# A change to a kernel

A Trainium2 kernel in raw Bass. Each change is traced through the code before it is run; then its result is given, and at the end why.

## The inputs

From the reference program:

~~~python
kernel_name = 'mk_lm_tower_d1_tok_ids768_r4_5d402c'
~~~

The reference program's inputs, by name, type and shape:

~~~text
x: int32 [2, 1024]
mask_BS_f1_0: float32 [2, 1024]
L0_tok_W3: float32 [64, 5, 3]
L0_tok_W5: float32 [64, 5, 5]
L0_tok_W7: float32 [64, 5, 7]
L0_tok_ln_gamma: float32 [192]
L0_tok_ln_beta: float32 [192]
L0_attn_qkv_w: float32 [2304, 192]
L0_attn_qkv_b: float32 [2304]
L0_attn_proj_w: float32 [192, 768]
L0_attn_proj_b: float32 [192]
L0_ffn_gumbel_weights: float32 [3]
L0_ffn_n1l_g: float32 [192]
L0_ffn_n1l_b: float32 [192]
L0_ffn_n1s_g: float32 [192]
L0_ffn_n1s_b: float32 [192]
L0_ffn_w_qkv: float32 [192, 576]
L0_ffn_w_proj: float32 [192, 192]
L0_ffn_b_proj: float32 [192]
L0_ffn_n2l_g: float32 [192]
L0_ffn_n2l_b: float32 [192]
L0_ffn_n2s_g: float32 [192]
L0_ffn_n2s_b: float32 [192]
L0_ffn_w_fc1: float32 [192, 768]
L0_ffn_b_fc1: float32 [768]
L0_ffn_w_fc2: float32 [768, 192]
L0_ffn_b_fc2: float32 [192]
~~~

## The kernel

This version passes the check below. Parts that the changes do not touch are left out, as marked.

~~~python
from contextlib import ExitStack
import concourse.bass as bass
from concourse import mybir
F32 = mybir.dt.float32
F32R = mybir.dt.float32r
BF16 = mybir.dt.bfloat16
I32 = mybir.dt.int32
ALU = mybir.AluOpType
ACT = mybir.ActivationFunctionType
AX = mybir.AxisListType
P = 128
B = 2
S = 1024
N = B * S
C = 192
CH = C - P
TB = N // P
KB = S // P
HALF = S // 2
H = 12
D1 = 64
D2 = 16
PAIRS = H // 2
MROW = 96
KC = MROW + 2
CONV_ROWS = 99
# ... lines 27 to 30 left out
NROT = 3
NP = 4
def tower(nc, a, out):
    with ExitStack() as ctx:
        def sb(name, shape, dt=F32):
            return ctx.enter_context(nc.sbuf_tensor(name, shape, dt))
        def sem(name):
            return ctx.enter_context(nc.semaphore(name))
        PS = ctx.enter_context(nc.psum_tensor("PS", [P, 8, HALF], F32))
# ... lines 40 to 42 left out
        HT = sb("HT", [P, TB, C])
        XAh = sb("XAh", [P, N], F32R)
        XAl = sb("XAl", [P, N], F32R)
        XC = sb("XC", [P, N], F32R)
        BIG = sb("BIG", [P, 12288])
        QK = sb("QK", [P, 8 * S], F32R)
        PA = sb("PA", [P, 6 * S])
        TQ = sb("TQ", [P, S])
        HH = sb("HH", [P, S], F32R)
        LL = sb("LL", [P, S], F32R)
        V1 = sb("V1", [P, B, KB, P])
        WRAW = sb("WRAW", [P, 2, 3, P])
        WH = sb("WH", [P, 2, 3, P], F32R)
        WL = sb("WL", [P, 2, 3, P], F32R)
        WP1 = sb("WP1", [P, 2, PAIRS, C])
        WP2 = sb("WP2", [MROW, B, 2, C])
        MZ = sb("MZ", [P, 2, KB, P], BF16)
        MC = sb("MC", [P, 2, KB])
        DEN = sb("DEN", [P, HALF])
        REC = sb("REC", [P, HALF])
        ORAW = sb("ORAW", [P, HALF])
# ... lines 64 to 73 stand in the diff
        qks = sb("qks", [P, 1])
        bvc = sb("bvc", [P, PAIRS])
        maskc = sb("maskc", [P, TB])
# ... lines 77 to 79 left out
        rows = sb("rows", [P, 5, C])
        bias1 = sb("bias1", [P, C])
        bias2 = sb("bias2", [P, B, C])
        biasM = sb("biasM", [P, B, C])
# ... lines 84 to 87 left out
        def q2_of(u):
            return QK[:, (4 + u % 2) * S:(5 + u % 2) * S]
        def k2_of(u):
            return QK[:, (6 + u % 2) * S:(7 + u % 2) * S]
# ... lines 92 to 95 left out
        def prob(i):
            return PA[:, (i % NP) * S:(i % NP + 1) * S]
        def psum_of(u):
            return PA[:, (NP + u % 2) * S:(NP + 1 + u % 2) * S]
        OT = BIG[:, :].rearrange("p (b h x n) -> p b h x n", b=B, h=PAIRS, x=2)
        Y = BIG[:, 0:TB * C].rearrange("p (t c) -> p t c", t=TB)
        NT = BIG[:, TB * C:TB * C + TB * 2 * P].rearrange("p (t c) -> p t c", t=TB)
        V2W = D2 + 1
        V2 = BIG[:, 6144:6144 + B * KB * H * V2W].rearrange("p (b t h d) -> p b t h d", b=B, t=KB, h=H)
        O2S = [BIG[:, 9600 + 256 * i:9856 + 256 * i] for i in range(2)]
        HB = BIG[:, 3072:3072 + 3 * FB * HALF].rearrange("p (e m n) -> p e m n", e=3, m=FB)
        V2S = V1[:, 0, :, :].rearrange("p a b -> p (a b)")[:, 0:3 * KB * V2W].rearrange("p (u t d) -> p u t d", u=3, t=KB)
        O2U = [x[0:MROW, :].bitcast(F32).rearrange("p (g n) -> p g n", g=2) for x in (XAh, XAl)]
        R2 = [x.rearrange("p (b n) -> p b n", b=B) for x in (XC[0:MROW, :].bitcast(F32), BIG[0:MROW, 7168:9216])]
        O2 = BIG[0:MROW, 3072:3072 + 4 * S].rearrange("p (g b n) -> p g b n", g=2, b=B)
# ... lines 111 to 113 left out
        W2R = BIG[:, 9408:9408 + 6 * C]
        W2h = QK[:, 6 * S:6 * S + 6 * C]
        W2l = [QK[:, 6 * S + 6 * C:6 * S + 9 * C], WL[:, :, :, :].rearrange("p a b c -> p (a b c)")[:, 0:3 * C]]
# ... lines 117 to 123 stand in the diff
        RD = nc.dram_tensor("RD", [2, B, H // 2, S], F32, kind="Internal").ap()
        phase_done = sem("phase_done")
        loads = sem("loads")
        dve_step = sem("dve_step")
        act_step = sem("act_step")
        pool_step = sem("pool_step")
        consts = sem("consts")
# ... lines 131 to 136 stand in the diff
        xt_high = sem("xt_high")
        xt_t = sem("xt_t")
        xt_low = sem("xt_low")
# ... lines 140 to 144 left out
        rowmax = sem("rowmax")
# ... lines 146 to 148 left out
        rot_done = sem("rot_done")
        pv_done = sem("pv_done")
        psum_step = sem("psum_step")
        o_copied = sem("o_copied")
        rec_done = sem("rec_done")
        ot_done = sem("ot_done")
# ... lines 155 to 158 left out
        proj_ready = sem("proj_ready")
        proj_used = sem("proj_used")
# ... lines 161 to 179 left out
        def barrier(eng, name):
            nphase[name] = nphase.get(name, 0) + 1
# ... lines 182 to 187 stand in the diff
        def unit_tiles(j, var):
            t = []
# ... lines 190 to 207 left out
        START = [PRO, PRO + BODY0 - BODY, PRO + BODY0 + (PAIRS - 2) * BODY]
        tile_no = [{key_of(t): START[var] + n for n, t in enumerate(t for j in range(4) for t in unit_tiles(j, var))}
                   for var in (FIRST, MID, LAST)]
        R1 = START[LAST] + len(tile_no[LAST])
# ... lines 212 to 219 left out
        VBLK = [range(0, 3), range(3, 6), range(6, 8)]
# ... lines 221 to 224 left out
        def _(sp):
            for dst, src in [(PA[0:CONV_ROWS, 0:N].bitcast(I32), a["windows"]), (PA[0:CONV_ROWS, N:N + C], a["convw"]),
                             (vocab[:, :], a["vocab"]), (maskc[:, :], a["mask"]), (identF[:, :], a["ident"]),
                             (gcols[:, :, :, :, :].rearrange("p a b c d -> p (a b c d)"), a["gcols"]),
                             (qks[:, :], a["qks"]), (bvc[:, :], a["bvc"]), (b1c[:, :], a["b1c"]),
                             (WP1[:, :, :, :].rearrange("p a b c -> p (a b c)"), a["wp1"]),
                             (WP2[:, 0, :, :].rearrange("p b c -> p (b c)"), a["wp2"]),
# ... lines 232 to 239 stand in the diff
                sp.wait_ge(ll_done, nth)
                mb, mc = moved_b[k % 2], moved_c[k % 2]
                for dst, src, sem_ in [(q_of(k)[0:D1], HH[0:D1], mb), (q_of(k)[D1:P], LL[0:D1], mb),
                                       (k_of(k)[0:D1], HH[D1:P], mb), (k_of(k)[D1:P], HH[D1:P], mb),
                                       (q2_of(k)[0:D1], HH[0:D1], mc), (k2_of(k)[0:D1], LL[D1:P], mc)]:
                    sp.dma_start(dst.bitcast(F32), src.bitcast(F32)).then_inc(sem_, 16)
# ... lines 246 to 260 left out
                    move(j, nth)
            body1(0, FIRST)
# ... lines 263 to 272 stand in the diff
                for part in range(2):
                    sp.dma_start(k3_of(k)[2 * D2 * part:2 * D2 * part + 2 * D2].bitcast(F32),
                                 KD[b, h, D2 * part:D2 * part + D2].unsqueeze(0).broadcast_to([2, D2, S]))\
                        .then_inc(loaded3[k % 3], 16)
            for n, (m, b) in enumerate(M2):
                sp.wait_ge(q2_high, 2 * n + 2)
                sp.wait_ge(q2_low, 2 * n + 2)
                dst = (QD if m < 2 else KD)[b, 6 * (m % 2):6 * (m % 2) + 6]
                sp.dma_start(dst[:, 0:D2, :], HS[n % 2][0:MROW].bitcast(F32)).then_inc(q2_stored[n % 2], 16)
# ... lines 282 to 333 left out
            for i in range(2):
                sp.wait_ge(o2_stored[i], 64 * (H + 1))
            gather(1, 3, 6)
            sums(1)
            sp.dma_start(PA[:, 4 * FB * C:4 * FB * C + 2 * F], a["wfc1"]).then_inc(w_loaded, 16)
            sp.wait_ge(w_loaded, 32)
# ... lines 340 to 347 stand in the diff
            sp.wait_ge(stored, 16 * TB)
            barrier(sp, "sp")
        @block.gpsimd
        def _(pool):
            nc.gpsimd.memset(ones[:, :], 1.0).then_inc(consts, 1)
            nc.gpsimd.memset(MZ[:, :, :, :], 0.0).then_inc(consts, 1)
            pool.wait_ge(loads, 16 * 13)
            nc.gpsimd.tensor_scalar(WP2[:, 1, :, :], WP2[:, 0, :, :], gw[0:MROW, 0:1], None, ALU.mult).then_inc(pool_step, 1)
            nc.gpsimd.tensor_scalar(bias2[:, 1, :], rows[:, 3, :], gw[:, 0:1], None, ALU.mult).then_inc(pool_step, 1)
# ... lines 357 to 364 stand in the diff
                    u = 4 * p + j
                    for i in range(1, KB):
                        pool.wait_ge(rot_done, number(var, p, (j, "C", 1, i)) + 1)
                        if i == 1:
                            pool.wait_ge(rec_done, 4 * u + 4)
                            nc.gpsimd.tensor_tensor(psum_of(j), prob(0), prob(1), ALU.add).then_inc(psum_step, 1)
                        else:
                            pool.wait_ge(psum_step, NP + 7 * u + i - 1)
                            nc.gpsimd.tensor_tensor(psum_of(j), prob(i), psum_of(j), ALU.add).then_inc(psum_step, 1)
            body1(0, FIRST)
# ... lines 375 to 392 stand in the diff
                stage_v(u % 2, u // 2, u)
            def body2(it, last):
# ... lines 395 to 400 left out
            body2(H // 3 - 1, True)
            pool.wait_ge(w_loaded, 48)
            w = PA[:, 0:FB * C]
# ... lines 404 to 411 stand in the diff
            act.wait_ge(loads, 16 * 13)
            for t in range(TB):
# ... lines 414 to 439 stand in the diff
            def t_half(k, hh, hcol, n):
                take(n)
                nc.scalar.activation(TQ[:, HALF * hh:HALF * hh + HALF], rotT[k % NROT], ACT.Identity,
                                     scale=qks[:, 0:1], bias=qkbs[:, hcol:hcol + 1]).then_inc(rot_done, 1)
            def v_tile(k, b, part, n):
                take(n)
                blk = VBLK[part]
                nc.scalar.activation(V1[:, b, blk[0]:blk[-1] + 1, :].rearrange("p t d -> p (t d)"),
                                     rotT[k % NROT][:, 0:P * len(blk)], ACT.Copy).then_inc(rot_done, 1)
# ... lines 449 to 489 left out
            def copy_o(u):
                act.wait_ge(pv_done, NP + KB * (u + 1))
                act.wait_ge(ot_done, 2 * u + 2)
                nc.scalar.activation(ORAW[:, :], psO, ACT.Copy).then_inc(o_copied, 1)
            body1(0, FIRST)
            with act.Fori(1, PAIRS - 1) as p:
# ... lines 496 to 507 stand in the diff
                    if hh == 0 and n >= 2:
                        act.wait_ge(q2_stored[n % 2], 32 * (n // 2))
                    nc.scalar.activation(HS[n % 2][0:MROW, HALF * hh:HALF * hh + HALF], PS[0:MROW, (2 * n + hh) % 4, :],
                                         ACT.Identity, scale=0.25 if m < 2 else 1.0).then_inc(q2_high, 1)
# ... lines 512 to 521 left out
            def body2(it, last):
                for j in range(6):
                    u = 6 * it + j
                    k = ROT2 * j + PRO2
                    for i in range(KB):
                        if i == 7:
                            if not (last and j == 5):
                                for hh in range(2):
                                    act.wait_ge(rot_ready, base + it * 6 * ROT2 + k + 1)
                                    nc.scalar.activation(q3_of(j + 1)[MROW:MROW + 2, HALF * hh:HALF * hh + HALF],
                                                         rotT[k % NROT][MROW:MROW + 2, :], ACT.Copy).then_inc(rot_done, 1)
                                    k += 1
                        for hh in range(2):
                            act.wait_ge(rot_ready, base + it * 6 * ROT2 + k + 1)
                            if hh == 0:
                                act.wait_ge(pv_done, PV1 - NP + KB * u + i + 1)
                            nc.scalar.activation(prob(i)[:, HALF * hh:HALF * hh + HALF], rotT[k % NROT], ACT.Exp)\
                                .then_inc(rot_done, 1)
                            k += 1
# ... lines 541 to 550 stand in the diff
                    for m in range(FB):
                        act.wait_ge(fc1_ready, nh + 1)
# ... lines 553 to 559 left out
        def _(dve):
            cnt = [0]
            def link(ins):
                cnt[0] += 1
                ins.then_inc(dve_step, 1)
                dve.wait_ge(dve_step, cnt[0])
# ... lines 566 to 593 stand in the diff
            nc.vector.tensor_scalar(E, PA[0:CONV_ROWS, 0:N].bitcast(I32), vocab[0:CONV_ROWS, 0:1], None, ALU.is_equal)\
                .then_inc(conv_in, 1)
            link(nc.vector.tensor_copy(identB[:, :], identF[:, :]))
            dve.wait_ge(pool_step, 5)
            for i, heads, ch in ((1, HKEEP[1] * D2, KEEP[1]), (2, HKEEP[2] * D2, KEEP[2])):
                w = WP2[0:heads, 1, 0, 0:ch]
                note(nc.vector.scalar_tensor_tensor(out=w, in0=WP2[0:heads, 0, 0, 0:ch], scalar=gw[0:heads, i:i + 1], in1=w,
                                                    op0=ALU.mult, op1=ALU.add))
                for bias, r in ((bias2, 3), (biasM, 4)):
# ... lines 603 to 645 stand in the diff
                nc.vector.tensor_copy(WH[:, :, :, :], WRAW[:, :, :, :]).then_inc(wh_done, 1)
                dve.wait_ge(wh_done, 2 * p + 2)
                nc.vector.tensor_tensor(WL[:, :, :, :], WRAW[:, :, :, :], WH[:, :, :, :].bitcast(F32), ALU.subtract)\
                    .then_inc(wl_done, 1)
            def parts(u, n):
                dve.wait_ge(rot_done, n + 1)
                nc.vector.tensor_copy(HH[:, :], TQ[:, :]).then_inc(hh_done, 1)
# ... lines 653 to 723 left out
                body1(p, MID)
            body1(PAIRS - 1, LAST)
# ... lines 726 to 752 stand in the diff
                    if hh == 0 and n >= 2:
                        dve.wait_ge(q2_stored[n % 2], 32 * (n // 2))
                    s = slice(HALF * hh, HALF * hh + HALF)
                    nc.vector.scalar_tensor_tensor(out=LS[n % 2][0:MROW, s], in0=PS[0:MROW, (2 * n + hh) % 4, :],
                                                   scalar=0.25 if m < 2 else 1.0, in1=HS[n % 2][0:MROW, s].bitcast(F32),
                                                   op0=ALU.mult, op1=ALU.subtract).then_inc(q2_low, 1)
# ... lines 759 to 804 left out
            Zh, Zl = QK[0:MROW, 4 * F:5 * F], QK[0:MROW, 5 * F:6 * F]
            link(nc.vector.tensor_copy(Mh, raw))
# ... lines 807 to 831 stand in the diff
            barrier(dve, "dve")
        @block.tensor
# ... lines 834 to 858 stand in the diff
            def a_tile(k, b, hd, hh):
                for c, (x, w, r) in enumerate(CHUNKS):
                    mm = pe.matmul(rotT[k % NROT], w[:, r, hd, :], x[:, S * b + HALF * hh:S * b + HALF * hh + HALF],
                                   start=(c == 0), stop=(c == len(CHUNKS) - 1))
                mm.then_inc(rot_ready, 1)
            def v_tile(k, b, part):
                for x_, t in enumerate(VBLK[part]):
                    for c, (x, w, r) in enumerate(CHUNKS):
                        mm = pe.matmul(rotT[k % NROT][:, P * x_:P * x_ + P], x[:, S * b + P * t:S * b + P * t + P],
                                       w[:, r, 2, :], start=(c == 0), stop=(c == len(CHUNKS) - 1))
                mm.then_inc(rot_ready, 1)
            def m_tile(k, j, hh):
                for i in range(4):
                    mm = pe.matmul(rotT[k % NROT][:, P * i:P * i + P], MZ[:, j % 2, 4 * hh + i, :], identB[:, :],
                                   start=True, stop=True)
                mm.then_inc(rot_ready, 1)
            def b_tile(q, k_, i, n):
                pe.wait_ge(rowmax, n - 1)
                for hh in range(2):
                    mm = pe.matmul(scoreB[i % 2][:, hh, :], q[:, P * i:P * i + P], k_[:, HALF * hh:HALF * hh + HALF],
# ... lines 879 to 884 stand in the diff
                a_tile(n, 0, n // 2, n % 2)
            for part in range(3):
# ... lines 887 to 889 left out
            for i in range(KB):
                if i < 2:
                    for hh in range(2):
                        mm = pe.matmul(scoreB[i % 2][:, hh, :], q_of(0)[:, P * i:P * i + P],
# ... lines 894 to 903 left out
            def pv(j, i, u):
# ... lines 905 to 907 left out
                for lo in range(2):
                    half = lo if odd == 0 else 1 - lo
                    mm = pe.matmul(psO[D1 * lo:D1 * lo + D1, :], V1[:, b, i, D1 * odd:D1 * odd + D1],
# ... lines 911 to 964 left out
            def pv_wait(j, i, p, var):
                pe.wait_ge(rot_done, number(var, p, (j, "C", 1, i)) + 1)
# ... lines 967 to 970 left out
            pv_wait(3, KB - 1, PAIRS - 1, LAST)
            pv(3, KB - 1, 4 * PAIRS - 1)
# ... lines 973 to 994 stand in the diff
                m, b = M2[n // 2]
                if n >= 4:
                    pe.wait_ge(q2_low, n - 3)
                for c, (x, w, o) in enumerate(CH2):
                    mm = pe.matmul(PS[0:MROW, n % 4, :], w[:, o + MROW * m:o + MROW * m + MROW],
                                   x[:, S * b + HALF * (n % 2):S * b + HALF * (n % 2) + HALF], start=(c == 0), stop=(c == 4))
                mm.then_inc(q2_ready, 1)
            for t in range(TB):
                if t >= 4:
                    pe.wait_ge(q2_high, 16 + t - 3)
                for c, (x, w, o) in enumerate(CH2):
                    mm = pe.matmul(PS[:, 4 + t % 4, 0:C], x[:, P * t:P * t + P], w[:, o + 2 * C:o + 3 * C],
# ... lines 1007 to 1013 stand in the diff
                    pe.wait_ge(loaded3[n // KB], LOADS3)
                b_tile(q3_of(n // KB), k3_of(n // KB), n % KB, KB * UB + n)
            pe.wait_ge(mz_ready, UB + 2)
            pe.wait_ge(q2_high, 16 + TB)
            for hh in range(2):
                m_tile(hh, 0, hh)
            pe.wait_ge(rot_done, R1 + PRO2)
            def pv2(j, i, u):
# ... lines 1022 to 1024 left out
                for g in range(4):
                    mm = pe.matmul(psO[32 * g:32 * g + V2W, 0:256], V2S[:, j % 3, i, :], prob(i)[:, 256 * g:256 * g + 256],
                                   start=(i == 0), stop=(i == KB - 1))
                mm.then_inc(pv_done, 1)
            def body2(it, last):
                base = R1 + it * 6 * ROT2
                for j in range(6):
                    u = 6 * it + j
                    k = ROT2 * j + PRO2
                    for i in range(KB):
# ... lines 1035 to 1046 left out
                        for hh in range(2):
                            pe.wait_ge(rot_done, base + k - NROT + 1)
                            mm = pe.matmul(rotT[k % NROT], k3_of(j)[0:KC, P * i:P * i + P],
# ... lines 1050 to 1060 left out
                pe.wait_ge(rot_done, base + kk[1] + 1)
# ... lines 1062 to 1065 left out
            body2(H // 3 - 1, True)
            pe.wait_ge(rowmax, KB * 2 * UB)
            pe.wait_ge(o2_copied, 2 * H + 1)
# ... lines 1069 to 1087 stand in the diff
            HALFW = [(XAh[0:MROW], Mh[0:MROW], 0), (XAl[0:MROW], Mh[0:MROW], 0), (XAh[0:MROW], Ml[0:MROW], 0)]
            THIRD = [(XAh[0:MROW], Zh, 0), (XAl[0:MROW], Zh, 0), (XAh[0:MROW], Zl, 0)]
            pe.wait_ge(pool_step, 5 + 3)
            nh = 0
            for g in range(4):
                evals = [0] if g < 2 else [0, 1, 2]
                for e in evals:
                    chunks = (FULL, HALFW, THIRD)[e]
                    for m in range(FB):
                        if nh >= 4:
                            pe.wait_ge(fc1_used, nh - 3)
                        for c, (x, w, o) in enumerate(chunks):
                            mm = pe.matmul(PS[:, nh % 4, :], w[:, o + P * m:o + P * m + P], x[:, HALF * g:HALF * g + HALF],
# ... lines 1101 to 1129 left out
    for at in (0, 64):
# ... lines 1131 to 1148 left out
    for s_, n_ in ((1, "n1"), (2, "n2")):
# ... lines 1150 to 1185 left out
~~~

## The check

Each version is built for the chip and then run in the instruction-level simulator with its race detector on. The run must end, and the outputs must be finite and agree with the reference within bounds. A version can fail by a data race, a semaphore race, a deadlock, NaN or inf, wrong values, a read of memory that it has not written, or a refusal by the build. The simulator fills memory that was never written with NaN and refuses most reads of bytes that still belong to an earlier tile. The race detector takes semaphore waits and drains, with what follows from them, as order. Queue order serves between TensorE's matmuls and transposes, except in the row-tile case below; on another engine it does not order a compute instruction's write after an earlier compute instruction's read, whatever the distance. It also counts as data races, when nothing orders them, two engines on one PSUM bank and 32-partition quadrant, reads included; two matmuls from different row tiles of one tiling mode into one bank and quadrant; and two Pool instructions in which different Q7 cores both read or both write the same 16 partitions, the cores being counted from each operand's start partition. A wait on an engine's compute instruction covers its earlier compute instructions. Most reads of SBUF or PSUM bytes last written under another tensor's name are refused, padding included.

## Change 1, to the kernel above

~~~diff
--- before.py
+++ after.py
@@ -64,10 +64,11 @@
         identF = sb("identF", [P, P])
         identB = sb("identB", [P, P], BF16)
         ones = sb("ones", [P, D1])
-        STAT = sb("STAT", [P, TB, 6])
-        MV = sb("MV", [P, TB, 2])
-        SD = sb("SD", [P, TB])
-        RS = sb("RS", [P, TB])
+        STAT = sb("STAT", [P, 5, TB, 6])
+        MV = sb("MV", [P, 5, TB, 2])
+        SD = sb("SD", [P, 5, TB])
+        RS = sb("RS", [P, 5, TB])
+        NB = sb("NB", [P, 5, TB])
         gcols = sb("gcols", [P, 3, B, 2, 2])
         qkb = sb("qkb", [P, 2])
         qkbs = sb("qkbs", [P, 2])
@@ -117,7 +118,11 @@
         HS = [HH[:, :], PA[:, 4 * S:5 * S].bitcast(F32R)]
         LS = [LL[:, :], PA[:, 5 * S:6 * S].bitcast(F32R)]
         M2 = [(m, b) for m in (0, 2, 1, 3) for b in range(B)]
-        XS = V1[:, :, :, :].rearrange("p b t d -> p (b t d)")
+        def xs(stage, g, c):
+            at = PA[:, 4 * S:6 * S] if stage == 0 else V1[:, :, :, :].rearrange("p b t d -> p (b t d)")
+            return at[:, (2 * (g % 2) + c) * HALF:(2 * (g % 2) + c + 1) * HALF]
+        def xbank(stage, g, c):
+            return PS[:, (4 if stage else 0) + 2 * (g % 2) + c, :]
         QD = nc.dram_tensor("QD", [B, H, 2 * D2, S], F32, kind="Internal").ap()
         KD = nc.dram_tensor("KD", [B, H, 2 * D2, S], F32, kind="Internal").ap()
         OD = nc.dram_tensor("OD", [B, H, V2W, S], F32, kind="Internal").ap()
@@ -131,6 +136,12 @@
         conv_in = sem("conv_in")
         conv_out = sem("conv_out")
         h0_ready = sem("h0_ready")
+        bias_ready = sem("bias_ready")
+        rs_ready = sem("rs_ready")
+        norm_done = sem("norm_done")
+        affine_done = sem("affine_done")
+        twice_done = sem("twice_done")
+        ht_ready = sem("ht_ready")
         var_ready = sem("var_ready")
         std_ready = sem("std_ready")
         tr_done = sem("tr_done")
@@ -182,6 +193,13 @@
             eng.drain().then_inc(phase_done, 1)
             eng.wait_ge(phase_done, 5 * nphase[name])
         block = ctx.enter_context(nc.Block())
+        LN = [(HT, HT, 1e-12), (HT, NT, 1e-5), (HT, Y, 1e-5), (Y, NT, 1e-5), (Y, NT, 1e-5)]
+        DOUBLE = [(0, 0), (0, 1), (1, 0), (0, 2), (1, 1), (0, 3), (1, 2), (1, 3)]
+        ITEMS = [[(j, g) for j, g in DOUBLE], [(2 + j, g) for j, g in DOUBLE], [(4, g) for g in range(4)]]
+        ITEM0 = [0, 8, 16]
+        TAKE = [{4: [0], 6: [1], 7: [2, 3]}, {4: [0], 6: [1], 7: [2, 3]}, {1: [0], 2: [1], 3: [2, 3]}]
+        def normed(stage, j, g):
+            return 4 * (ITEM0[stage] + ITEMS[stage].index((j, g)) + 1)
         BSLOT = [0, 0, 1, 2, 2, 2, 1, 0]
         PRO = 9
         FIRST, MID, LAST = range(3)
@@ -232,8 +250,6 @@
                              (gw[:, :], a["gw"].partition_broadcast(P)),
                              (rows[:, :, :], a["rows"].partition_broadcast(P))]:
                 sp.dma_start(dst, src).then_inc(loads, 16)
-            barrier(sp, "sp")
-            barrier(sp, "sp")
             sp.dma_start(WRAW[:, :, :, :].rearrange("p a b c -> p (a b c)"), a["w1"][0]).then_inc(raw1, 16)
             sp.dma_start(qkb[:, :], a["qkb"][0]).then_inc(raw1, 16)
             def move(k, nth):
@@ -263,10 +279,8 @@
             with sp.Fori(1, PAIRS - 1) as p:
                 body1(p, MID)
             body1(PAIRS - 1, LAST)
-            barrier(sp, "sp")
-            barrier(sp, "sp")
+            sp.wait_ge(norm_done, normed(1, 3, 3))
             sp.dma_start(W2R, a["w2qkv"]).then_inc(w_loaded, 16)
-            barrier(sp, "sp")
             def load3(b, h, k):
                 sp.dma_start(q3_of(k)[0:4 * D2].bitcast(F32), QD[b, h].unsqueeze(0).broadcast_to([2, 2 * D2, S]))\
                     .then_inc(loaded3[k % 3], 16)
@@ -340,8 +354,6 @@
             reciprocals_out(1)
             reciprocals_in(1)
             sp.dma_start(PA[:, 0:FB * C], a["wfc2"]).then_inc(w_loaded, 16)
-            barrier(sp, "sp")
-            barrier(sp, "sp")
             for t in range(TB):
                 sp.wait_ge(fc2_used, t + 1)
                 sp.dma_start(out[P * t:P * t + P, :], HT[:, t, :]).then_inc(stored, 16)
@@ -357,8 +369,34 @@
             nc.gpsimd.tensor_scalar(biasM[:, 1, :], rows[:, 4, :], gw[:, 0:1], None, ALU.mult).then_inc(pool_step, 1)
             nc.gpsimd.tensor_copy(bias2[:, 0, :], rows[:, 3, :]).then_inc(pool_step, 1)
             nc.gpsimd.tensor_copy(biasM[:, 0, :], rows[:, 4, :]).then_inc(pool_step, 1)
-            barrier(pool, "pool")
-            barrier(pool, "pool")
+            pool.wait_ge(pool_step, 5)
+            for i in range(2):
+                nc.gpsimd.memset(q2_of(i)[D1:P].bitcast(F32), 0.0).then_inc(consts, 1)
+                nc.gpsimd.memset(k2_of(i)[D1:P].bitcast(F32), 0.0).then_inc(consts, 1)
+            pool.wait_ge(consts, 6)
+            for i in range(2):
+                nc.gpsimd.memset(k2_of(i)[MROW:MROW + 2].bitcast(F32), 1.0).then_inc(consts, 1)
+            pool.wait_ge(consts, 8)
+            naff = [0]
+            def affine(g):
+                pool.wait_ge(norm_done, normed(0, 0, g))
+                blocks = HT[:, 4 * g:4 * g + 4, :]
+                for r, op in ((0, ALU.mult), (1, ALU.add)):
+                    naff[0] += 1
+                    nc.gpsimd.tensor_tensor(blocks, blocks, rows[:, r, :].unsqueeze(1).broadcast_to([P, 4, C]), op)\
+                        .then_inc(affine_done, 1)
+                    pool.wait_ge(affine_done, naff[0])
+            def twice(stage, j, g):
+                pool.wait_ge(norm_done, normed(stage, j, g))
+                nc.gpsimd.tensor_copy(NT[:, 4 * g:4 * g + 4, C:2 * P], NT[:, 4 * g:4 * g + 4, P:C]).then_inc(twice_done, 1)
+            for j, g in ITEMS[0]:
+                if j == 0:
+                    affine(g)
+                else:
+                    twice(0, 1, g)
+            pool.wait_ge(bias_ready, 1)
+            nc.gpsimd.tensor_tensor(HT[:, :, :], HT[:, :, :], bias1[:, :].unsqueeze(1).broadcast_to([P, TB, C]), ALU.add)\
+                .then_inc(ht_ready, 1)
             pool.sem_inc(psum_step, NP)
             def body1(p, var):
                 for j in range(4):
@@ -375,18 +413,24 @@
             with pool.Fori(1, PAIRS - 1) as p:
                 body1(p, MID)
             body1(PAIRS - 1, LAST)
-            barrier(pool, "pool")
+            pool.wait_ge(norm_done, normed(1, 2, 0))
+            pool.wait_ge(psum_step, NP + 7 * 2 * 2 * H)
             for i in range(3):
                 nc.gpsimd.memset(q3_of(i)[D1:P].bitcast(F32), 0.0).then_inc(consts, 1)
                 nc.gpsimd.memset(k3_of(i)[D1:P].bitcast(F32), 0.0).then_inc(consts, 1)
-            pool.wait_ge(consts, 4 + 6)
+            pool.wait_ge(consts, 8 + 6)
             for i in range(3):
                 nc.gpsimd.memset(k3_of(i)[MROW:MROW + 2].bitcast(F32), 1.0).then_inc(consts, 1)
-            barrier(pool, "pool")
-            barrier(pool, "pool")
+            pool.wait_ge(consts, 8 + 9)
+            for g in range(4):
+                twice(1, 3, g)
+            pool.wait_ge(tr_done, 8)
             nc.gpsimd.memset(V2[:, :, :, :, D2:V2W], 1.0).then_inc(consts, 1)
             pool.wait_ge(q2_high, 16 + TB)
-            pool.wait_ge(consts, 4 + 9 + 1)
+            pool.wait_ge(consts, 8 + 9 + 1)
+            for b in range(B):
+                nc.gpsimd.tensor_tensor(HT[:, KB * b:KB * b + KB, :], HT[:, KB * b:KB * b + KB, :],
+                                        biasM[:, b, :].unsqueeze(1).broadcast_to([P, KB, C]), ALU.add).then_inc(ht_ready, 1)
             def stage_v(b, h, k):
                 nc.gpsimd.tensor_copy(V2S[:, k % 3, :, :], V2[:, b, :, h, :]).then_inc(v2s_ready, 1)
             for u in range(3):
@@ -404,8 +448,10 @@
             for i in range(3):
                 nc.gpsimd.tensor_scalar(PA[:, (i + 1) * FB * C:(i + 2) * FB * C], w, gw[:, i:i + 1], None, ALU.mult)\
                     .then_inc(pool_step, 1)
-            barrier(pool, "pool")
-            barrier(pool, "pool")
+            for g in range(4):
+                twice(2, 4, g)
+            pool.wait_ge(ht_ready, 3)
+            nc.gpsimd.tensor_tensor(HT[:, :, :], HT[:, :, :], Y[:, :, :], ALU.add).then_inc(ht_ready, 1)
             barrier(pool, "pool")
         @block.scalar
         def _(act):
@@ -414,26 +460,35 @@
                 act.wait_ge(conv_out, t // 2 * 2 + 2)
                 nc.scalar.activation(HT[:, t, :], PS[:, t // 2, 256 * (t % 2):256 * (t % 2) + C], ACT.Identity,
                                      scale=maskc[:, t:t + 1]).then_inc(h0_ready, 1)
-            nstd = [0]
-            def std():
-                nstd[0] += 1
-                act.wait_ge(var_ready, nstd[0])
-                nc.scalar.activation(SD[:, :], SD[:, :], ACT.Sqrt).then_inc(std_ready, 1)
-            std()
-            std()
-            barrier(act, "act")
             nx = [0]
-            def transposed(stage):
-                for g in range(4):
-                    nx[0] += 1
-                    act.wait_ge(tr_done, nx[0])
-                    cols = slice(HALF * g, HALF * g + HALF)
-                    for c, dst in ((0, XAh), (1, XC)):
-                        nc.scalar.activation(dst[:, cols], PS[:, 2 * (g % 2) + c, :], ACT.Identity,
-                                             scale=gcols[:, stage, g // 2, c, 0:1], bias=gcols[:, stage, g // 2, c, 1:2])\
-                            .then_inc(xt_high, 1)
-            transposed(0)
-            barrier(act, "act")
+            def x_parts(stage, g):
+                nx[0] += 1
+                act.wait_ge(tr_done, nx[0])
+                if g >= 2:
+                    act.wait_ge(xt_low, 2 * (nx[0] - 2))
+                cols = slice(HALF * g, HALF * g + HALF)
+                for c, dst in ((0, XAh), (1, XC)):
+                    for to, s_ in ((xs(stage, g, c), xt_t), (dst[:, cols], xt_high)):
+                        nc.scalar.activation(to, xbank(stage, g, c), ACT.Identity, scale=gcols[:, stage, g // 2, c, 0:1],
+                                             bias=gcols[:, stage, g // 2, c, 1:2]).then_inc(s_, 1)
+            def layer_norms(stage):
+                def deviation(k):
+                    j, g = ITEMS[stage][k]
+                    act.wait_ge(var_ready, ITEM0[stage] + k + 1)
+                    sd = SD[:, j, 4 * g:4 * g + 4]
+                    nc.scalar.activation(sd, sd, ACT.Sqrt).then_inc(std_ready, 1)
+                deviation(0)
+                for k, (j, g) in enumerate(ITEMS[stage]):
+                    if k + 1 < len(ITEMS[stage]):
+                        deviation(k + 1)
+                    act.wait_ge(rs_ready, ITEM0[stage] + k + 1)
+                    src, dst, _ = LN[j]
+                    for t in range(4 * g, 4 * g + 4):
+                        nc.scalar.activation(dst[:, t, 0:C], src[:, t, :], ACT.Identity, scale=RS[:, j, t:t + 1],
+                                             bias=NB[:, j, t:t + 1]).then_inc(norm_done, 1)
+                    for g_ in TAKE[stage].get(k, []):
+                        x_parts(stage, g_)
+            layer_norms(0)
             act.sem_inc(o_copied, 1)
             def take(n):
                 act.wait_ge(rot_ready, n + 1)
@@ -496,12 +551,7 @@
                 body1(p, MID)
             body1(PAIRS - 1, LAST)
             copy_o(4 * PAIRS - 1)
-            barrier(act, "act")
-            std()
-            std()
-            barrier(act, "act")
-            transposed(1)
-            barrier(act, "act")
+            layer_norms(1)
             for n, (m, b) in enumerate(M2):
                 for hh in range(2):
                     act.wait_ge(q2_ready, 2 * n + hh + 1)
@@ -541,10 +591,7 @@
             with act.Fori(0, H // 3 - 1) as it:
                 body2(it, False)
             body2(H // 3 - 1, True)
-            std()
-            barrier(act, "act")
-            transposed(2)
-            barrier(act, "act")
+            layer_norms(2)
             nh = 0
             for g in range(4):
                 for e in range(1 if g < 2 else 3):
@@ -566,28 +613,45 @@
             def note(ins):
                 cnt[0] += 1
                 ins.then_inc(dve_step, 1)
-            nln = [0]
-            def stats(src, eps):
-                for t in range(TB):
-                    note(nc.vector.bn_stats(STAT[:, t, :], src[:, t, :]))
-                dve.wait_ge(dve_step, cnt[0])
-                for t in range(TB):
-                    note(nc.vector.bn_aggr(MV[:, t, :], STAT[:, t, :]))
-                dve.wait_ge(dve_step, cnt[0])
-                nln[0] += 1
-                nc.vector.tensor_scalar(SD[:, :], MV[:, :, 1], eps, None, ALU.add).then_inc(var_ready, 1)
-                dve.wait_ge(std_ready, nln[0])
-                link(nc.vector.reciprocal(RS[:, :], SD[:, :]))
-            def twice():
-                link(nc.vector.tensor_copy(NT[:, :, C:2 * P], NT[:, :, P:C]))
-            def normalise(dst, src):
-                for t in range(TB):
-                    note(nc.vector.tensor_scalar(dst[:, t, 0:C], src[:, t, :], MV[:, t, 0:1], RS[:, t:t + 1],
-                                                 ALU.subtract, ALU.mult))
-                dve.wait_ge(dve_step, cnt[0])
+            nx = [0]
+            def x_low(stage, g):
+                nx[0] += 1
+                n = nx[0]
+                cols = slice(HALF * g, HALF * g + HALF)
+                dve.wait_ge(xt_high, 2 * n - 1)
+                nc.vector.tensor_tensor(XAl[:, cols], xs(stage, g, 0), XAh[:, cols].bitcast(F32), ALU.subtract)\
+                    .then_inc(xt_low, 1)
+                dve.wait_ge(xt_high, 2 * n)
+                nc.vector.tensor_tensor(XC[64:P, cols], xs(stage, g, 1)[64:P], XC[64:P, cols].bitcast(F32), ALU.subtract)\
+                    .then_inc(xt_low, 1)
+            def layer_norms(stage, before):
+                def stats(k):
+                    j, g = ITEMS[stage][k]
+                    before(j, g)
+                    src, _, eps = LN[j]
+                    blocks = range(4 * g, 4 * g + 4)
+                    for t in blocks:
+                        note(nc.vector.bn_stats(STAT[:, j, t, :], src[:, t, :]))
+                    dve.wait_ge(dve_step, cnt[0])
+                    for t in blocks:
+                        note(nc.vector.bn_aggr(MV[:, j, t, :], STAT[:, j, t, :]))
+                    dve.wait_ge(dve_step, cnt[0])
+                    nc.vector.tensor_scalar(SD[:, j, 4 * g:4 * g + 4], MV[:, j, 4 * g:4 * g + 4, 1], eps, None, ALU.add)\
+                        .then_inc(var_ready, 1)
+                stats(0)
+                for k, (j, g) in enumerate(ITEMS[stage]):
+                    if k + 1 < len(ITEMS[stage]):
+                        stats(k + 1)
+                    cols = slice(4 * g, 4 * g + 4)
+                    dve.wait_ge(std_ready, ITEM0[stage] + k + 1)
+                    link(nc.vector.reciprocal(RS[:, j, cols], SD[:, j, cols]))
+                    nc.vector.scalar_tensor_tensor(out=NB[:, j, cols], in0=MV[:, j, cols, 0], scalar=-1.0, in1=RS[:, j, cols],
+                                                   op0=ALU.mult, op1=ALU.mult).then_inc(rs_ready, 1)
+                    for g_ in TAKE[stage].get(k, []):
+                        x_low(stage, g_)
             dve.wait_ge(loads, 16 * 13)
             E = QK[0:CONV_ROWS, 0:N]
-            WS = WH[:, :, :, :].rearrange("p a b c -> p (a b c)")[0:CONV_ROWS, 0:C]
+            WS = HH[0:CONV_ROWS, 0:C]
             link(nc.vector.tensor_copy(WS, PA[0:CONV_ROWS, N:N + C]))
             link(nc.vector.tensor_tensor(WS[64:CONV_ROWS], PA[64:CONV_ROWS, N:N + C], WS[64:CONV_ROWS].bitcast(F32),
                                          ALU.subtract))
@@ -603,43 +667,14 @@
                     note(nc.vector.scalar_tensor_tensor(out=bias[:, 1, 0:ch], in0=rows[:, r, 0:ch], scalar=gw[:, i:i + 1],
                                                         in1=bias[:, 1, 0:ch], op0=ALU.mult, op1=ALU.add))
                 dve.wait_ge(dve_step, cnt[0])
-            dve.wait_ge(h0_ready, TB)
-            stats(HT, 1e-12)
-            normalise(HT, HT)
-            g3 = rows[:, 0, :].unsqueeze(1).broadcast_to([P, TB, C])
-            b3 = rows[:, 1, :].unsqueeze(1).broadcast_to([P, TB, C])
-            link(nc.vector.tensor_tensor(HT[:, :, :], HT[:, :, :], g3, ALU.mult))
-            link(nc.vector.tensor_tensor(HT[:, :, :], HT[:, :, :], b3, ALU.add))
-            stats(HT, 1e-5)
-            normalise(NT, HT)
-            twice()
-            barrier(dve, "dve")
-            nx = [0]
-            def transposed(stage):
-                for g in range(4):
-                    nx[0] += 1
-                    n = nx[0]
-                    cols = slice(HALF * g, HALF * g + HALF)
-                    t = [XS[:, (2 * (g % 2) + c) * HALF:(2 * (g % 2) + c + 1) * HALF] for c in range(2)]
-                    if g >= 2:
-                        dve.wait_ge(xt_low, 2 * (n - 2))
-                    for c in range(2):
-                        dve.wait_ge(xt_high, 2 * (n - 1) + c + 1)
-                        nc.vector.tensor_scalar(t[c], PS[:, 2 * (g % 2) + c, :], gcols[:, stage, g // 2, c, 0:1],
-                                                gcols[:, stage, g // 2, c, 1:2], ALU.mult, ALU.add).then_inc(xt_t, 1)
-                    dve.wait_ge(xt_t, 2 * n)
-                    nc.vector.tensor_tensor(XAl[:, cols], t[0], XAh[:, cols].bitcast(F32), ALU.subtract).then_inc(xt_low, 1)
-                    nc.vector.tensor_tensor(XC[64:P, cols], t[1][64:P], XC[64:P, cols].bitcast(F32), ALU.subtract)\
-                        .then_inc(xt_low, 1)
-                dve.wait_ge(xt_low, 2 * nx[0])
-            transposed(0)
-            for i in range(2):
-                note(nc.vector.memset(q2_of(i)[D1:P].bitcast(F32), 0.0))
-                note(nc.vector.memset(k2_of(i)[D1:P].bitcast(F32), 0.0))
-            dve.wait_ge(dve_step, cnt[0])
-            for i in range(2):
-                nc.vector.memset(k2_of(i)[MROW:MROW + 2].bitcast(F32), 1.0).then_inc(consts, 1)
-            barrier(dve, "dve")
+            dve.wait_ge(proj_ready, 1)
+            nc.vector.tensor_tensor(bias1[:, :], PS[:, 7, 0:C], rows[:, 2, :], ALU.add).then_inc(bias_ready, 1)
+            def before0(j, g):
+                if j == 0:
+                    dve.wait_ge(h0_ready, 4 * g + 4)
+                else:
+                    dve.wait_ge(affine_done, 2 * g + 2)
+            layer_norms(0, before0)
             def split_w(p):
                 dve.wait_ge(raw1, 32 * p + 32)
                 nc.vector.tensor_scalar(qkbs[:, :], qkb[:, :], qks[:, 0:1], None, ALU.mult).then_inc(wh_done, 1)
@@ -726,27 +761,25 @@
             for q in range(4):
                 recip(4 * PAIRS - 1, q, number(LAST, PAIRS - 1, (3, "D", 0, 0)))
             outputs(4 * PAIRS - 1, 3, PAIRS - 1)
-            barrier(dve, "dve")
-            dve.wait_ge(proj_ready, 1)
-            link(nc.vector.tensor_tensor(bias1[:, :], PS[:, 7, 0:C], rows[:, 2, :], ALU.add))
-            for t in range(TB):
-                link(nc.vector.tensor_tensor(HT[:, t, :], HT[:, t, :], bias1[:, :], ALU.add))
-                dve.wait_ge(proj_ready, t + 2)
-                nc.vector.tensor_tensor(HT[:, t, :], PS[:, t % 7, 0:C], HT[:, t, :], ALU.add).then_inc(proj_used, 1)
-            dve.wait_ge(proj_used, TB)
-            stats(HT, 1e-5)
-            normalise(Y, HT)
-            stats(Y, 1e-5)
-            normalise(NT, Y)
-            twice()
-            barrier(dve, "dve")
+            def before1(j, g):
+                if j == 2:
+                    for t in range(4 * g, 4 * g + 4):
+                        dve.wait_ge(proj_ready, t + 2)
+                        note_used(nc.vector.tensor_tensor(HT[:, t, :], PS[:, t % 4, 0:C], HT[:, t, :], ALU.add))
+                    dve.wait_ge(proj_used, used[0])
+                else:
+                    dve.wait_ge(norm_done, normed(1, 2, g))
+            used = [0]
+            def note_used(ins):
+                used[0] += 1
+                ins.then_inc(proj_used, 1)
+            dve.wait_ge(ht_ready, 1)
+            layer_norms(1, before1)
             dve.wait_ge(w_loaded, 16)
             link(nc.vector.tensor_copy(W2h, W2R))
             for i in range(2):
                 s = slice(3 * C * i, 3 * C * i + 3 * C)
                 nc.vector.tensor_tensor(W2l[i], W2R[:, s], W2h[:, s].bitcast(F32), ALU.subtract).then_inc(wl_done, 1)
-            transposed(1)
-            barrier(dve, "dve")
             for n, (m, b) in enumerate(M2):
                 for hh in range(2):
                     dve.wait_ge(q2_high, 2 * n + hh + 1)
@@ -807,25 +840,17 @@
             link(nc.vector.tensor_tensor(Ml, raw, Mh.bitcast(F32), ALU.subtract))
             scale_outputs(1)
             dve.wait_ge(dve_step, cnt[0])
-            for t in range(TB):
-                dve.wait_ge(proj_ready, TB + 1 + t + 1)
-                nc.vector.tensor_tensor(Y[:, t, :], PS[:, t % 8, 0:C], Y[:, t, :], ALU.add).then_inc(proj_used, 1)
             note(nc.vector.memset(Zh[64:MROW].bitcast(F32), 0.0))
             note(nc.vector.memset(Zl[64:MROW].bitcast(F32), 0.0))
             note(nc.vector.tensor_copy(Zh[0:64], Mh[0:64, 0:F].bitcast(F32)))
             note(nc.vector.tensor_copy(Zl[0:64], Ml[0:64, 0:F].bitcast(F32)))
-            dve.wait_ge(proj_used, 2 * TB)
-            stats(Y, 1e-5)
-            normalise(NT, Y)
-            twice()
-            link(nc.vector.tensor_tensor(HT[:, :, :], HT[:, :, :], Y[:, :, :], ALU.add))
-            for b in range(B):
-                note(nc.vector.tensor_tensor(HT[:, KB * b:KB * b + KB, :], HT[:, KB * b:KB * b + KB, :],
-                                             biasM[:, b, :].unsqueeze(1).broadcast_to([P, KB, C]), ALU.add))
-            dve.wait_ge(dve_step, cnt[0])
-            barrier(dve, "dve")
-            transposed(2)
-            barrier(dve, "dve")
+            def before2(j, g):
+                for t in range(4 * g, 4 * g + 4):
+                    dve.wait_ge(proj_ready, TB + 1 + t + 1)
+                    note_used(nc.vector.tensor_tensor(Y[:, t, :], PS[:, t % 4, 0:C], Y[:, t, :], ALU.add))
+                dve.wait_ge(proj_used, used[0])
+            layer_norms(2, before2)
+            dve.wait_ge(ht_ready, 4)
             for t in range(TB):
                 dve.wait_ge(fc2_ready, t + 1)
                 nc.vector.tensor_tensor(HT[:, t, :], PS[:, 4 + t % 4, 0:C], HT[:, t, :], ALU.add).then_inc(fc2_used, 1)
@@ -834,25 +859,29 @@
         def _(pe):
             pe.wait_ge(conv_in, 1)
             pe.wait_ge(dve_step, 2)
-            WS = WH[:, :, :, :].rearrange("p a b c -> p (a b c)")[0:CONV_ROWS, 0:C]
+            WS = HH[0:CONV_ROWS, 0:C]
             for t in range(TB):
                 pe.matmul(PS[:, t // 2, 256 * (t % 2):256 * (t % 2) + C], QK[0:CONV_ROWS, P * t:P * t + P], WS,
                           start=True, stop=True).then_inc(conv_out, 1)
-            barrier(pe, "pe")
+            pe.wait_ge(h0_ready, TB)
+            for p in range(PAIRS):
+                mm = pe.matmul(PS[:, 7, 0:C], bvc[:, p:p + 1].broadcast_to([P, P]), WP1[:, 0, p, :],
+                               start=(p == 0), stop=(p == PAIRS - 1))
+            mm.then_inc(proj_ready, 1)
             nx = [0]
-            def transposed():
-                n0 = nx[0]
-                for g in range(4):
-                    if g >= 2:
-                        pe.wait_ge(xt_t, 2 * (n0 + g - 1))
-                    for tb in range(4):
-                        pe.transpose(PS[:, 2 * (g % 2), P * tb:P * tb + P], NT[:, 4 * g + tb, 0:P], identF[:, :])
-                        c2 = NT[:, 4 * g + tb, P:2 * P]
-                        mm = pe.transpose(PS[:, 2 * (g % 2) + 1, P * tb:P * tb + P], c2, identF[:, :])
-                    mm.then_inc(tr_done, 1)
-                nx[0] += 4
-            transposed()
-            barrier(pe, "pe")
+            def transpose(stage, g):
+                nx[0] += 1
+                pe.wait_ge(twice_done, nx[0])
+                if g >= 2:
+                    pe.wait_ge(xt_high, 2 * (nx[0] - 2))
+                for tb in range(4):
+                    cols = slice(P * tb, P * tb + P)
+                    pe.transpose(xbank(stage, g, 0)[:, cols], NT[:, 4 * g + tb, 0:P], identF[:, :])
+                    mm = pe.transpose(xbank(stage, g, 1)[:, cols], NT[:, 4 * g + tb, P:2 * P], identF[:, :])
+                mm.then_inc(tr_done, 1)
+            for g in range(4):
+                transpose(0, g)
+            pe.wait_ge(xt_low, 8)
             def free(n):
                 pe.wait_ge(rot_done, n - NROT + 1)
             CHUNKS = [(XAh, WH, 0), (XAl, WH, 0), (XAh, WL, 0), (XC, WH, 1), (XC, WL, 1)]
@@ -879,6 +908,7 @@
                                    start=True, stop=True)
                 mm.then_inc(b_ready, 1)
             pe.wait_ge(wl_done, 1)
+            pe.wait_ge(bias_ready, 1)
             for n in range(4):
                 if n == 3:
                     free(n)
@@ -973,22 +1003,22 @@
             k = tile_no[LAST][(3, "D", 0, 0)]
             free(k)
             den(k, 3, 4 * PAIRS - 1)
-            barrier(pe, "pe")
-            for p in range(PAIRS):
-                mm = pe.matmul(PS[:, 7, 0:C], bvc[:, p:p + 1].broadcast_to([P, P]), WP1[:, 0, p, :],
-                               start=(p == 0), stop=(p == PAIRS - 1))
-            mm.then_inc(proj_ready, 1)
+            pe.wait_ge(rowmax, KB * 2 * 2 * H)
             for t in range(TB):
                 b, half, blk = t // KB, t % KB // 4, t % 4
-                if t >= 7:
-                    pe.wait_ge(proj_used, t - 6)
+                if t % KB == 0:
+                    pe.wait_ge(ot_done, 2 + 2 * (2 * 2 * H - 2 + 2 * b))
+                if t >= 4:
+                    pe.wait_ge(proj_used, t - 3)
                 for p in range(PAIRS):
-                    mm = pe.matmul(PS[:, t % 7, 0:C], OT[:, b, p, half, P * blk:P * blk + P], WP1[:, half, p, :],
+                    mm = pe.matmul(PS[:, t % 4, 0:C], OT[:, b, p, half, P * blk:P * blk + P], WP1[:, half, p, :],
                                    start=(p == 0), stop=(p == PAIRS - 1))
                 mm.then_inc(proj_ready, 1)
-            barrier(pe, "pe")
-            transposed()
-            barrier(pe, "pe")
+            pe.wait_ge(rot_done, R1)
+            pe.wait_ge(o_copied, 1 + 2 * 2 * H)
+            for g in range(4):
+                transpose(1, g)
+            pe.wait_ge(xt_low, 16)
             CH2 = [(XAh, W2h, 0), (XAl, W2h, 0), (XAh, W2l[0], 0), (XC, W2h, 3 * C), (XC, W2l[1], 0)]
             pe.wait_ge(wl_done, PAIRS + 2)
             for n in range(16):
@@ -1007,7 +1037,7 @@
                                    start=(c == 0), stop=(c == 4))
                 mm.then_inc(q2_ready, 1)
             UB = 2 * H
-            pe.wait_ge(consts, 4 + 9 + 1)
+            pe.wait_ge(consts, 8 + 9 + 1)
             pe.wait_ge(q2_low, 16)
             for n in range(AHEAD):
                 if n % KB == 0:
@@ -1069,19 +1099,19 @@
             pe.wait_ge(ot_done, 2 + 2 * UB + 2)
             def proj2(t, g):
                 b, blk = t // KB, t % KB
-                return pe.matmul(PS[:, t % 8, 0:C], O2[:, g, b, P * blk:P * blk + P], WP2[:, b, g, :],
+                return pe.matmul(PS[:, t % 4, 0:C], O2[:, g, b, P * blk:P * blk + P], WP2[:, b, g, :],
                                  start=(g == 0), stop=(g == 1))
-            for t in range(8):
+            for t in range(4):
                 proj2(t, 0)
             pe.wait_ge(ot_done, 2 + 2 * UB + 4)
             for t in range(TB):
-                if t >= 8:
-                    pe.wait_ge(proj_used, TB + t - 7)
+                if t >= 4:
+                    pe.wait_ge(proj_used, TB + t - 3)
                     proj2(t, 0)
                 proj2(t, 1).then_inc(proj_ready, 1)
-            barrier(pe, "pe")
-            transposed()
-            barrier(pe, "pe")
+            for g in range(4):
+                transpose(2, g)
+            pe.wait_ge(xt_low, 24)
             Mh, Ml = QK[:, 0:2 * F], QK[:, 2 * F:4 * F]
             Zh, Zl = QK[0:MROW, 4 * F:5 * F], QK[0:MROW, 5 * F:6 * F]
             FULL = [(XAh, Mh, 0), (XAl, Mh, 0), (XAh, Ml, 0), (XC, Mh, F), (XC, Ml, F)]
~~~

### Trace

1. The diff in its order.
- STAT, MV, SD and RS gain a leading 5, and NB is new.
- XS becomes `xs(stage, g, c)`: PA[4S:6S] in stage 0, V1 afterwards. `xbank` gives banks 0-3 in stage 0 and 4-7 afterwards.
- Six semaphores are new: bias_ready, rs_ready, norm_done, affine_done, twice_done, ht_ready.
- LN, DOUBLE, ITEMS, TAKE and `normed` are added.
- SP: barriers go, and W2R waits for norm_done.
- Pool: takes the q2/k2 memsets, affine, twice and the HT adds. It gains a wait on psum_step before the q3/k3 memsets.
- ACT: normalises, and writes both xs and the high parts.
- DVE: grouped statistics, x_low, and before0/1/2.
- PE: the bias matmul moves forward, transposes run per group, and projections use four banks with waits on rowmax, ot_done, rot_done and o_copied in place of barriers.

2. Space. STAT grows 384 to 1920 B, MV 128 to 640, SD and RS 64 to 320 each, and NB adds 320: 2880 B more. The printed tensors sum to about 207,968 B against about 208 KiB usable. The remaining ones (vocab, gw, qkb, b1c and some unseen) look like small columns, but their declarations are partly left out, so the exact total cannot be formed. No refusal is shown.

3. Setup buffers. WS is now HH[0:99, 0:192]. DVE writes it through `link`, and PE reads it after `conv_in` and `dve_step` 2. HH is next written in `parts`, behind rot_done, which follows PE's work. E uses QK[0:2048], while the Pool memsets cover QK[4096:8192], so they are disjoint. consts counts ones and MZ (2), four memsets (6), two more (8), matching waits 6 and 8.

4. Does the stage 0 interleaving block itself? DVE runs stats(0), stats(1), RS 0, then stats(2) for item (1,0), which waits `affine_done` 2. ACT has deviation(0), deviation(1), `rs_ready` 1 and norm 0, giving norm_done 4 = normed(0,0,0). Pool then runs affine(0) and raises affine_done to 2. A middle trip: stats(6) for (1,2) waits affine_done 6. Pool's order is affine 0, affine 1, twice 0, affine 2, needing norms of items 0-3, all complete at k=3. Last: stats(7) needs affine(3), whose norm is item 5, done before k=6. It advances.

5. Transposes in stage 0. twice(0,1,0) waits item 2, 4*3=12. PE waits twice_done 1, then tr_done 1, and ACT's x_parts runs at k=4. For g=2, PE waits xt_high 2, the last read of banks 0 and 1; ACT waits xt_low 2, which DVE's x_low at k=4 supplies. For g=3 the figures are 4 and 4, supplied at k=6. `xt_high` 2n-1 also covers ACT's preceding xs write. XC[64:P] and xs[64:P] start in one quadrant. These orders hold.

6. Bias. PE waits h0_ready 16, so ACT has left bank 7. DVE reads bank 7 and raises bias_ready, and PE waits `bias_ready` 1 before attention reuses the banks. Pool's add into HT follows twice(0,1,3), hence normed(0,1,3)=32, after all stage 0 reads of HT. DVE later waits ht_ready 1.

7. Could stage 1's Y overwrite OT that PE still needs? Y group 0 is BIG[0:768], overlapping OT of b=0, half 1, blocks 0-1 (t=4, 5). ACT's norm 0 follows deviation(1), which needs stats of (2,1), hence proj_ready for t=7. All of b=0 has been read by then. NT group 3, BIG[6144:7168], belongs to b=1 and follows item 5, hence t=15. Closed by the one-item lead of `deviation(k + 1)`.

8. The counts replacing the barrier. H=12 and PAIRS=6. Stage 1 units are u = 4*p + j with p 0..5 and j 0..3: 0..23, or 24 units = 2*H. The new waits use 2*2*H = 48. Does any of these counters advance twice per unit, so that 48 is right?

9. psum_step: Pool does `sem_inc(psum_step, NP)` (4), then 7 increments per unit for i=1..7. Its own wait is `NP + 7 * u + i - 1`. First unit: after it 4+7=11. Middle, u=12: after it 4+91=95. Last, u=23: 4+168=172. The new line is `pool.wait_ge(psum_step, NP + 7 * 2 * 2 * H)` = 4+336=340. Pool is itself the printed producer and has issued all 24 units, so no later increment can arrive past the wait. 172 never reaches 340.

10. rowmax: `b_tile(..., n)` waits n-1, and stage 2 begins numbering at KB*UB = 8*24 = 192, so stage 1 supplies 192. The final wait after both stages is `KB * 2 * UB` = 384. The new stage 1 wait `KB * 2 * 2 * H` is also 384, a value due only after stage 2. PE stops there before projection t=0.

11. ot_done: copy_o waits 2u+2, so the value after unit 23 is 50; stage 2's `2 + 2 * UB + 2` = 52 agrees with that base. The new line at t=0 asks 2+2*(48-2)=94. o_copied: one initial increment plus 24 copies is 25, but 1+48=49 is asked. All four counts are off by the same factor of two, which excludes a different counting rule in one of them.

12. Consequence. With PE held at rowmax 384, proj_ready stays at 1. DVE's before1(2,0) waits for proj_ready 2, ACT waits for var_ready, SP waits for `norm_done`, and Pool waits for norm_done first. Stage 2, the only source of more rowmax, lies behind PE. The cycle is closed on every schedule.

13. Remaining places. Stage 2 has `proj_used` TB+t-3 with four banks and matches before2's running count. ht_ready counts 1, then 2 and 3, then 4. Final consts is 8+9+1=18. These agree but, `ht_ready` 1 apart, are not reached.

14. Weighing. No earlier race or unwritten read follows from the printed lines, and the over-counted waits are certain. The forecast is that the run reaches the end of the first attention and stands still there.

Verdict before the run: it deadlocks (chance of passing: 3 in 100).

### Result

The version deadlocked.

~~~text
DeadlockException: Deadlock detected!
simulate(): machine quiescent with 29 timeline(s) still parked — deadlock:
  core 0 I-1058: parked on SemWait { wait: SyncWait { sync_type: semaphore, id: 111, ant_name: Some("norm_done"), wait_mode: sem_ge_imm, wait_value: Some(36), wait_reg: None }, receive_overhead_ns: 8 }
  core 0 I-205: parked on SemWait { wait: SyncWait { sync_type: semaphore, id: 111, ant_name: Some("norm_done"), wait_mode: sem_ge_imm, wait_value: Some(64), wait_reg: None }, receive_overhead_ns: 0 }
  core 0 I-2497: parked on SemWait { wait: SyncWait { sync_type: semaphore, id: 115, ant_name: Some("var_ready"), wait_mode: sem_ge_imm, wait_value: Some(9), wait_reg: None }, receive_overhead_ns: 8 }
[cut]
~~~

## Trying a fix

Steps 8 to 12 found it: norm_done 36 (Pool), norm_done 64 (SP) and var_ready 9 (ACT) hang on PE; the message is cut. All four 48-unit counts need 24. Separately, stage 2's norm of group 1 overwrites O2 columns that t=12 to 15 read: ACT needs proj_ready 33.

~~~diff
--- before.py
+++ after.py
@@ -415,5 +415,5 @@
             body1(PAIRS - 1, LAST)
             pool.wait_ge(norm_done, normed(1, 2, 0))
-            pool.wait_ge(psum_step, NP + 7 * 2 * 2 * H)
+            pool.wait_ge(psum_step, NP + 7 * 2 * H)
             for i in range(3):
                 nc.gpsimd.memset(q3_of(i)[D1:P].bitcast(F32), 0.0).then_inc(consts, 1)
@@ -483,4 +483,6 @@
                         deviation(k + 1)
                     act.wait_ge(rs_ready, ITEM0[stage] + k + 1)
+                    if stage == 2 and k == 1:
+                        act.wait_ge(proj_ready, 2 * TB + 1)
                     src, dst, _ = LN[j]
                     for t in range(4 * g, 4 * g + 4):
@@ -1004,9 +1006,9 @@
             free(k)
             den(k, 3, 4 * PAIRS - 1)
-            pe.wait_ge(rowmax, KB * 2 * 2 * H)
+            pe.wait_ge(rowmax, KB * 2 * H)
             for t in range(TB):
                 b, half, blk = t // KB, t % KB // 4, t % 4
                 if t % KB == 0:
-                    pe.wait_ge(ot_done, 2 + 2 * (2 * 2 * H - 2 + 2 * b))
+                    pe.wait_ge(ot_done, 2 + 2 * (2 * H - 2 + 2 * b))
                 if t >= 4:
                     pe.wait_ge(proj_used, t - 3)
@@ -1016,5 +1018,5 @@
                 mm.then_inc(proj_ready, 1)
             pe.wait_ge(rot_done, R1)
-            pe.wait_ge(o_copied, 1 + 2 * 2 * H)
+            pe.wait_ge(o_copied, 1 + 2 * H)
             for g in range(4):
                 transpose(1, g)
~~~

The counts become 172, 192, 46 and 50, and 25, all reached by the first attention. The added wait for 33 cannot block: projection t=15 needs proj_used 28, which DVE supplies in stats(2) before ACT's item 1. Buffer reuse in the left-out lines of the second attention, formerly behind barriers, is the main remaining risk; a pass is likelier than not. Chance of passing: 77 in 100.

The patched version passed the check.

The run confirms that the five waits together pass the check; the patched version was not run on a chip. The four lowered counts cure the deadlock. The added wait on `proj_ready` gives up an overlap, ACT's norm of group 1 beside PE's projections t=12 to 15. The printed lines show no other order there, but no run tested that hunk alone, so its need is not proven.

## Why change 1 failed

The first attention's unit count is `4 * PAIRS`, hence 2*H. A wait must be reachable by increments that do not depend on it, and must cover the work it guards. The counts come from the code's own semaphore arithmetic; before the change barriers protected these lines. A chip would hang too: the Trainium skill on debugging hangs lists unsatisfiable semaphore waits as a cause.

The trace in hindsight. The forecast of a deadlock was right. Step 10 decided it, with step 12 closing the cycle.

Step 2, "about 207,968 B": the printed tensors sum to 208,076. That sum includes `qkb`, which the step lists among the remaining ones although the diff prints it.

Step 11, "All four counts are off by the same factor of two": only the unit count is doubled. The values are 340 against 172, 384 against 192, 94 against 46, and 49 against 25.

Step 13 checked only counts. In stage 2, NT group 1, BIG[4096:5120], lies over O2 g=0, b=1, and no printed line orders ACT's write after PE's reads for t=12 to 15. The patched version adds that order; this second fault stays likely, not shown.

That rowmax gains 8 and ot_done 2 per unit rests on other printed waits on these semaphores; the lines that raise them are left out.

To carry over. When a barrier is replaced by a wait on a running count, compute the counter's value at that point from the unit numbering and compare it with later waits on the same semaphore, here KB*UB against the doubled figure.
